# Node pipeline: the residual sums of the third and fourth layers move from SBUF into the convolution's PSUM bank, with the waits around them revised

A Trainium2 kernel in raw Bass, reviewed for correctness before it was run.

## The reference

~~~python
import numpy as np
import jax
import jax.numpy as jnp
def _softmax(x, axis=-1):
    return jax.nn.softmax(x, axis=axis)
def _gelu(x):
    return jax.nn.gelu(x, approximate=True)
def _silu(x):
    return jax.nn.silu(x)
def _sigmoid(x):
    return jax.nn.sigmoid(x)
def _layernorm(x, axis=-1, eps=1e-05):
    m = jnp.mean(x, axis=axis, keepdims=True)
    v = jnp.var(x, axis=axis, keepdims=True)
    return (x - m) / jnp.sqrt(v + eps)
def _scatter_add(tgt, idx, src, axis=0):
    return tgt.at[idx].add(src)
def _segment_sum(src, seg, n):
    return jax.ops.segment_sum(src, seg, n)
kernel_name = 'mk_gnn_preln_d4_gnn_r64_570b59'
def setup_inputs(seed: int=0):
    np.random.seed(seed)
    _w = jnp.asarray
    def _rec_inputs():
        import jax
        import jax.numpy as jnp
        _gk = jax.random.key(seed)
        x = -0.000202 + 1 * jax.random.normal(jax.random.fold_in(_gk, 1), (100000, 64), jnp.float32)
        src = jax.random.randint(jax.random.fold_in(_gk, 2), (25000,), 0, 100000, jnp.int32)
        dst = jax.random.randint(jax.random.fold_in(_gk, 3), (25000,), 0, 100000, jnp.int32)
        _o = jnp.argsort(dst, stable=True)
        src = src[_o]
        dst = dst[_o]
        edge_attr_32 = -9.77346e-05 + 0.999888 * jax.random.normal(jax.random.fold_in(_gk, 12), (25000, 32), jnp.float32)
        return (x, src, dst, edge_attr_32)
    x, src, dst, edge_attr_32 = _rec_inputs()
    def _L0_gnn_setup():
        import jax, jax.numpy as jnp
        import numpy as np
        N_NODES = 100000
        N_EDGES = 25000
        N_FEAT = 64
        E_FEAT = 32
        OUT_FEAT = 64
        def _xavier_normal(key, shape, gain):
            fan_out, fan_in = shape
            std = gain * np.sqrt(2.0 / (fan_in + fan_out))
            return jax.random.normal(key, shape, dtype=jnp.float32) * std
        key = jax.random.key(seed)
        ks = jax.random.split(key, 9)
        d_cat = 2 * N_FEAT + E_FEAT
        n_feat = jax.random.normal(ks[0], (N_NODES, N_FEAT), dtype=jnp.float32)
        e_feat = jax.random.normal(ks[1], (N_EDGES, E_FEAT), dtype=jnp.float32)
        src = jax.random.randint(ks[2], (N_EDGES,), 0, N_NODES, dtype=jnp.int32)
        dst = jax.random.randint(ks[3], (N_EDGES,), 0, N_NODES, dtype=jnp.int32)
        gain = np.sqrt(2.0)
        bound_msg = 1.0 / np.sqrt(d_cat)
        return {'n_feat': n_feat, 'e_feat': e_feat, 'src': src, 'dst': dst, 'W_msg_w': jax.random.uniform(ks[4], (OUT_FEAT, d_cat), jnp.float32, -bound_msg, bound_msg), 'W_msg_b': jax.random.uniform(ks[5], (OUT_FEAT,), jnp.float32, -bound_msg, bound_msg), 'W_w': _xavier_normal(ks[6], (2 * OUT_FEAT, d_cat), gain), 'W_b': jax.random.uniform(ks[7], (2 * OUT_FEAT,), jnp.float32, -bound_msg, bound_msg), 'a': _xavier_normal(ks[8], (2 * OUT_FEAT, 1), gain)}
    _L0_gnn_all = _L0_gnn_setup()
    _L0_gnn_in = {k: v for k, v in _L0_gnn_all.items() if k in ('W_msg_w', 'W_msg_b', 'W_w', 'W_b', 'a')}
    del _L0_gnn_all
    def _L1_gnn_setup():
        import jax, jax.numpy as jnp
        import numpy as np
        N_NODES = 100000
        N_EDGES = 25000
        D = 64
        key = jax.random.key(seed)
        k1, k2, k3, k4 = jax.random.split(key, 4)
        feat = jax.random.normal(k1, (N_NODES, D), dtype=jnp.float32)
        src = jax.random.randint(k2, (N_EDGES,), 0, N_NODES, dtype=jnp.int32)
        dst = jax.random.randint(k3, (N_EDGES,), 0, N_NODES, dtype=jnp.int32)
        bound = 1.0 / np.sqrt(D)
        fc_w = jax.random.uniform(k4, (D, D), dtype=jnp.float32, minval=-bound, maxval=bound)
        fc_b = jnp.zeros((D,), dtype=jnp.float32)
        return {'feat': feat, 'src': src, 'dst': dst, 'fc_w': fc_w, 'fc_b': fc_b}
    _L1_gnn_all = _L1_gnn_setup()
    _L1_gnn_in = {k: v for k, v in _L1_gnn_all.items() if k in ('fc_w', 'fc_b')}
    del _L1_gnn_all
    def _L2_gnn_setup():
        import jax, jax.numpy as jnp
        import numpy as np
        N_NODES = 50000
        N_EDGES = 12500
        D = 64
        def gcn_conv(x, W, b, src, dst, norm, num_nodes):
            h = x @ W
            msg = h[src] * norm[:, None]
            out = jax.ops.segment_sum(msg, dst, num_segments=num_nodes)
            return out + b
        key = jax.random.key(seed)
        k1, k2, k3, k4 = jax.random.split(key, 4)
        x = jax.random.normal(k1, (N_NODES, D), dtype=jnp.float32)
        edge_index = jax.random.randint(k2, (2, N_EDGES), 0, N_NODES, dtype=jnp.int64)
        W1 = jax.random.normal(k3, (D, D), dtype=jnp.float32) / np.sqrt(D)
        b1 = jnp.zeros((D,), dtype=jnp.float32)
        W2 = jax.random.normal(k4, (D, D), dtype=jnp.float32) / np.sqrt(D)
        b2 = jnp.zeros((D,), dtype=jnp.float32)
        return {'x': x, 'edge_index': edge_index, 'W1': W1, 'b1': b1, 'W2': W2, 'b2': b2}
    _L2_gnn_all = _L2_gnn_setup()
    _L2_gnn_in = {k: v for k, v in _L2_gnn_all.items() if k in ('W1', 'b1', 'W2', 'b2')}
    del _L2_gnn_all
    def _L3_gnn_setup():
        import jax, jax.numpy as jnp
        import numpy as np
        N_NODES = 100000
        def gcn_conv(x, src, dst, W, b):
            n = x.shape[0]
            xw = x @ W
            deg = jax.ops.segment_sum(jnp.ones_like(dst, dtype=xw.dtype), dst, num_segments=n)
            dinv = jnp.where(deg > 0, jax.lax.rsqrt(deg), 0.0)
            norm = dinv[src] * dinv[dst]
            out = jax.ops.segment_sum(norm[:, None] * xw[src], dst, num_segments=n)
            return out + b
        key = jax.random.key(seed)
        k1, k2, k3, k4, k5, k6 = jax.random.split(key, 6)
        d = 64
        E = 25000
        x = jax.random.normal(k1, (N_NODES, d), dtype=jnp.float32)
        edge_index = jax.random.randint(k2, (2, E), 0, N_NODES, dtype=jnp.int64)
        s = 1.0 / np.sqrt(d)
        W1 = jax.random.normal(k3, (d, d), dtype=jnp.float32) * s
        b1 = jax.random.normal(k4, (d,), dtype=jnp.float32) * 0.01
        W2 = jax.random.normal(k5, (d, d), dtype=jnp.float32) * s
        b2 = jax.random.normal(k6, (d,), dtype=jnp.float32) * 0.01
        return {'x': x, 'edge_index': edge_index, 'W1': W1, 'b1': b1, 'W2': W2, 'b2': b2}
    _L3_gnn_all = _L3_gnn_setup()
    _L3_gnn_in = {k: v for k, v in _L3_gnn_all.items() if k in ('W1', 'b1', 'W2', 'b2')}
    del _L3_gnn_all
    return {'x': x, 'src': src, 'dst': dst, 'edge_attr_32': edge_attr_32, 'L0_gnn_W_msg_w': _L0_gnn_in['W_msg_w'], 'L0_gnn_W_msg_b': _L0_gnn_in['W_msg_b'], 'L0_gnn_W_w': _L0_gnn_in['W_w'], 'L0_gnn_W_b': _L0_gnn_in['W_b'], 'L0_gnn_a': _L0_gnn_in['a'], 'L1_gnn_fc_w': _L1_gnn_in['fc_w'], 'L1_gnn_fc_b': _L1_gnn_in['fc_b'], 'L2_gnn_W1': _L2_gnn_in['W1'], 'L2_gnn_b1': _L2_gnn_in['b1'], 'L2_gnn_W2': _L2_gnn_in['W2'], 'L2_gnn_b2': _L2_gnn_in['b2'], 'L3_gnn_W1': _L3_gnn_in['W1'], 'L3_gnn_b1': _L3_gnn_in['b1'], 'L3_gnn_W2': _L3_gnn_in['W2'], 'L3_gnn_b2': _L3_gnn_in['b2']}
def reference(x, src, dst, edge_attr_32, L0_gnn_W_msg_w, L0_gnn_W_msg_b, L0_gnn_W_w, L0_gnn_W_b, L0_gnn_a, L1_gnn_fc_w, L1_gnn_fc_b, L2_gnn_W1, L2_gnn_b1, L2_gnn_W2, L2_gnn_b2, L3_gnn_W1, L3_gnn_b1, L3_gnn_W2, L3_gnn_b2):
    import jax
    import jax.numpy as jnp
    def _L0_gnn_ref(n_feat, e_feat, src, dst, W_msg_w, W_msg_b, W_w, W_b, a):
        import jax, jax.numpy as jnp
        import numpy as np
        N_NODES = 100000
        N_EDGES = 25000
        N_FEAT = 64
        E_FEAT = 32
        OUT_FEAT = 64
        def _xavier_normal(key, shape, gain):
            fan_out, fan_in = shape
            std = gain * np.sqrt(2.0 / (fan_in + fan_out))
            return jax.random.normal(key, shape, dtype=jnp.float32) * std
        feat_cat = jnp.concatenate([n_feat[src], n_feat[dst], e_feat], axis=1)
        w_feat = feat_cat @ W_w.T + W_b
        logits = jax.nn.leaky_relu(w_feat @ a[:, 0])
        seg_max = jax.ops.segment_max(logits, dst, num_segments=N_NODES)
        ex = jnp.exp(logits - seg_max[dst])
        seg_sum = jax.ops.segment_sum(ex, dst, num_segments=N_NODES)
        att = ex / seg_sum[dst]
        msg = feat_cat @ W_msg_w.T + W_msg_b
        agg = jax.ops.segment_sum(att[:, None] * msg, dst, num_segments=N_NODES)
        return jax.nn.relu(agg)
    def _L1_gnn_ref(feat, src, dst, fc_w, fc_b):
        import jax, jax.numpy as jnp
        import numpy as np
        N_NODES = 100000
        N_EDGES = 25000
        D = 64
        ones = jnp.ones((src.shape[0],), dtype=jnp.float32)
        out_deg = jnp.clip(jax.ops.segment_sum(ones, src, num_segments=N_NODES), 1.0)
        in_deg = jnp.clip(jax.ops.segment_sum(ones, dst, num_segments=N_NODES), 1.0)
        h = feat @ fc_w.T + fc_b
        h = h * (out_deg ** (-0.5))[:, None]
        agg = jax.ops.segment_sum(h[src], dst, num_segments=N_NODES)
        rst = agg * (in_deg ** (-0.5))[:, None]
        rst = rst + feat
        return rst
    def _L2_gnn_ref(x, edge_index, W1, b1, W2, b2):
        import jax, jax.numpy as jnp
        import numpy as np
        N_NODES = 50000
        N_EDGES = 12500
        D = 64
        def gcn_conv(x, W, b, src, dst, norm, num_nodes):
            h = x @ W
            msg = h[src] * norm[:, None]
            out = jax.ops.segment_sum(msg, dst, num_segments=num_nodes)
            return out + b
        num_nodes = x.shape[0]
        loops = jnp.arange(num_nodes, dtype=edge_index.dtype)
        src = jnp.concatenate([edge_index[0], loops])
        dst = jnp.concatenate([edge_index[1], loops])
        deg = jax.ops.segment_sum(jnp.ones_like(dst, dtype=x.dtype), dst, num_segments=num_nodes)
        dis = jnp.where(deg > 0, jax.lax.rsqrt(jnp.maximum(deg, 1.0)), 0.0)
        norm = dis[src] * dis[dst]
        out = gcn_conv(x, W1, b1, src, dst, norm, num_nodes)
        out = jax.nn.relu(out)
        out = jnp.where(out >= 0, out, 0.1 * out)
        out = gcn_conv(out, W2, b2, src, dst, norm, num_nodes)
        out = out + x
        return out
    def _L3_gnn_ref(x, edge_index, W1, b1, W2, b2):
        import jax, jax.numpy as jnp
        import numpy as np
        N_NODES = 100000
        def gcn_conv(x, src, dst, W, b):
            n = x.shape[0]
            xw = x @ W
            deg = jax.ops.segment_sum(jnp.ones_like(dst, dtype=xw.dtype), dst, num_segments=n)
            dinv = jnp.where(deg > 0, jax.lax.rsqrt(deg), 0.0)
            norm = dinv[src] * dinv[dst]
            out = jax.ops.segment_sum(norm[:, None] * xw[src], dst, num_segments=n)
            return out + b
        n = x.shape[0]
        loops = jnp.arange(n, dtype=edge_index.dtype)
        src = jnp.concatenate([edge_index[0], loops])
        dst = jnp.concatenate([edge_index[1], loops])
        out = jax.nn.relu(gcn_conv(x, src, dst, W1, b1))
        out = gcn_conv(out, src, dst, W2, b2)
        return jax.nn.relu(out + x)
    edge_index = jnp.stack([src, dst])
    h = jnp.maximum(_layernorm(x, axis=-1), 0.0)
    x = x + _L0_gnn_ref(h, edge_attr_32, src, dst, L0_gnn_W_msg_w, L0_gnn_W_msg_b, L0_gnn_W_w, L0_gnn_W_b, L0_gnn_a)
    h = jnp.maximum(_layernorm(x, axis=-1), 0.0)
    x = x + _L1_gnn_ref(h, src, dst, L1_gnn_fc_w, L1_gnn_fc_b)
    h = jnp.maximum(_layernorm(x, axis=-1), 0.0)
    x = x + _L2_gnn_ref(h, edge_index, L2_gnn_W1, L2_gnn_b1, L2_gnn_W2, L2_gnn_b2)
    h = jnp.maximum(_layernorm(x, axis=-1), 0.0)
    x = x + _L3_gnn_ref(h, edge_index, L3_gnn_W1, L3_gnn_b1, L3_gnn_W2, L3_gnn_b2)
    return x
_drawn_inputs = setup_inputs
def setup_inputs(seed=0):
    import zlib
    import numpy as np
    out = dict(_drawn_inputs(seed))
    spreads = {'L1_gnn_fc_b': (0.0, 0.348), 'L2_gnn_b1': (0.0, 0.32), 'L2_gnn_b2': (0.0, 0.1)}
    factors = {'L0_gnn_W_msg_b': 3.227,
     'L0_gnn_W_w': 39.896,
     'L0_gnn_W_b': 200.0,
     'L0_gnn_a': 3.972,
     'L3_gnn_b1': 23.899,
     'L3_gnn_b2': 21.596}
    for name, (base, spread) in spreads.items():
        noise = np.random.default_rng([zlib.crc32(name.encode()), seed]).standard_normal(out[name].shape)
        drawn = base * np.exp(spread * noise) if base else spread * noise
        out[name] = jnp.asarray(drawn.astype(out[name].dtype))
    for name, factor in factors.items():
        out[name] = (out[name] * factor).astype(out[name].dtype)
    return out
~~~

## The kernel before

This version passed the check below.

Parts that the change does not touch are left out, as marked.

~~~python
from contextlib import ExitStack
import concourse.bass as bass
from concourse import mybir
from concourse.alu_op_type import AluOpType as ALU
F32 = mybir.dt.float32
F16 = mybir.dt.float16
I32 = mybir.dt.int32
U8 = mybir.dt.uint8
ACT = mybir.ActivationFunctionType
AX = mybir.AxisListType
P = 128
N = 100000
E = 25000
F = 64
EF = 32
HQ = 98
TILES = 2 * HQ
HE = HQ * P
EPAD = TILES * P
COLS = TILES * F
ROWS = HE // 256
KP = 64 + ROWS
GP = 4
GROUPS = -(-HQ // GP)
W = GP * P
GT = 4
UR = 1024
NODE_UNITS = -(-N // UR)
HI = 128
LO = 784
HALF = LO // 2
EPS = 1e-5
FAR = 1e30
NOWHERE = float(1 << 20)
BEYOND = 32768.0
LEAD = 12
SHARED = 8
XRING = 4
EARLY = 24
LOCALS = GROUPS
UNITS = LOCALS + NODE_UNITS
LOOK_FRONT = 8
LOOK_SOFT = 14
LOOK_PACE = 8
STAGES = "ABCDEF"
NORMS = "ABD"
TICKS = UNITS + 7
SHARE = dict(A=1.0, B=0.72, C=1.0, D=0.72, E=1.0, F=1.05)
GAP = dict(A=2, B=2, C=2, D=2, E=2, F=0)
QUIET = dict(A=3, B=3, C=3, D=3, E=3, F=4)
# ... lines 51 to 61 left out
ORDER = [(st, g) for st in STAGES for g in range(GROUPS)]
TICKS_OF = node_ticks(ORDER)
AHEAD = [t for (st, g), ticks in zip(ORDER, TICKS_OF) for t in ticks if st in "BD" and LOCALS <= t < UNITS]
AHEAD = AHEAD[:len(AHEAD) // 2 * 2]
def own_norm(t):
    return LOCALS <= t < UNITS and t not in AHEAD
def norms_until(t):
    return sum(own_norm(u) for u in range(t))
def pairs_of(g):
    return min(GP, HQ - g * GP)
def need(eng, sem, value, cap=None):
    if isinstance(value, int):
        if value <= 0:
# ... lines 75 to 90 left out
def one(name, ctx, nc):
    sem = nc.alloc_semaphore(name)
# ... lines 93 to 106 left out
def build(nc, A, out):
    with ExitStack() as top:
        def sb(name, shape, dt=F32, ctx=top):
            return ctx.enter_context(nc.sbuf_tensor(name, shape, dt))
        def dram(name, shape, dt=F32):
            return nc.dram_tensor(name, shape, dt).ap()
        bank = [top.enter_context(nc.psum_tensor(f"bank{i}", [P, 512], F32)) for i in range(8)]
        C = dict(
            ident=sb("ident", [P, P]), center=sb("center", [P, P]), mean=sb("mean", [P, P]),
            eps=sb("eps", [P, 1]), wconv=sb("wconv", [P, 4, P]), bias=sb("bias", [P, 4]),
            fc=sb("fc", [P, P]), brow=sb("brow", [2, P]), halves=sb("halves", [2, P]),
            src=sb("src_i", [P, TILES], I32), scat=sb("scat_i", [P, TILES], I32), addr=sb("addr_i", [P, TILES], I32),
# ... lines 119 to 123 left out
        D = dict(
# ... lines 125 to 128 left out
            rows=[dram(f"slot_rows{i}", (P, COLS)) for i in range(5)],
            res=[dram(f"res{i}", (P, COLS)) for i in range(4)], h3=dram("h3_rows", (P, COLS)))
        K = dict(nc=nc, A=A, out=out, bank=bank, C=C, D=D, sb=sb)
        with ExitStack() as early:
# ... lines 133 to 148 left out
def index_phase(K, outer):
    nc, A, C, D, bank = K["nc"], K["A"], K["C"], K["D"], K["bank"]
    H = dict(
# ... lines 152 to 159 left out
    with Phase(nc) as ctx:
        def sb(name, shape, dt=F32):
            return ctx.enter_context(nc.sbuf_tensor(name, shape, dt))
# ... lines 163 to 189 left out
        with nc.Block() as block:
            NE = 4 + 4 + 1
            NW = 8 + 8 + 2 + 2 + 12 + 2 + 2
# ... lines 193 to 328 left out
            def _(sp):
# ... lines 330 to 359 left out
                for i, name in enumerate(bc):
                    for h in range(2):
                        if i < 4:
                            load(C["bias"][h * F:h * F + F, i:i + 1], A[name].rearrange("(f o) -> f o", o=1))
                        else:
                            load(C["brow"][h:h + 1, h * F:h * F + F], A[name].rearrange("(o f) -> o f", o=1))
# ... lines 366 to 451 left out
def front_phase(K, H):
    nc, A, C, D, bank = K["nc"], K["A"], K["C"], K["D"], K["bank"]
    n, un = GROUPS, len(AHEAD) // 2
    R, RH, XR = 4, 16, XRING
    with Phase(nc) as ctx:
        ctx.phase_sems.extend(H["held"])
        def sb(name, shape, dt=F32):
            return ctx.enter_context(nc.sbuf_tensor(f"fr_{name}", shape, dt))
# ... lines 460 to 467 left out
        h1T, hdT, eT = sb("h1T", [P, W]), sb("hdT", [P, W]), sb("eT", [F, W])
        x2 = sb("x2", [P, 2, W])
        xu, ucent, usq = sb("xu", [P, 3, 2 * W]), sb("ucent", [P, 2 * W]), sb("usq", [P, 2 * W])
        uvar, ulnv, urstd = (sb(a, [P, 16]) for a in ("uvar", "ulnv", "urstd"))
        mean, factor, umean, ufactor = (bank[5][:, 16 * i:16 * i + 16] for i in range(4))
        edge, logit = sb("edge", [P, 2, W // 2]), sb("logit", [2, 2, W])
        s = sems(nc, ctx, "fr", "zeroed hot far hot_d counted tabled logged rooted stored looked kx2:2 kxd:4 kh:2 x2 edges:2 "
                 "mean cent squared var lnv rstd factor hh h1_t hd_t e_t h1T hdT e0T e1T msg logits msg_out logit_out klog:2 "
                 "u_in:3 u_kept:3 umean ucent usq uvar ulnv urstd ufactor uh u_x2")
# ... lines 477 to 498 left out
        with nc.Block() as block:
            @block.sync
            def _(sp):
# ... lines 502 to 519 left out
                def load_units(g):
                    if g >= 3:
                        sp.wait_ge(s["u_kept"][g % 3], g // 3 * 16)
                    for j in range(2):
                        first = min((AHEAD[2 * g + j] - LOCALS) * UR, N - UR)
                        sp.dma_start(unit_rows(xu[:, g % 3, j * W:j * W + W]),
                                     A["x"][first:first + UR, :].rearrange("(p r) f -> p r f", r=UR // P)) \
# ... lines 527 to 530 left out
                def keep_rows(g):
                    k, w = g % XR, w_of(g)
                    sp.wait_ge(s["xd_in"][k], landed(g))
                    sp.dma_start(of_group(D["res"][0], g), xin[:, k, w:2 * w]).then_inc(s["kxd"][k], 16)
                def keep_h(g):
                    sp.wait_ge(s["hh"], g + 1)
                    sp.dma_start(of_group(D["local"][0], g), hh[:, g % 2, 0:w_of(g)]).then_inc(s["kh"][g % 2], 16)
                    sp.wait_ge(s["x2"], g + 1)
                    sp.dma_start(of_group(D["lx"], g), x2[:, g % 2, 0:w_of(g)]).then_inc(s["kx2"][g % 2], 16)
                def keep_logits(g):
                    sp.wait_ge(s["logit_out"], g + 1)
# ... lines 542 to 578 left out
            def _(gp):
                bound, bound_t = limit(gp, "x_limit", N), limit(gp, "table_limit", HI * LO)
                for i in range(EARLY, 2 * TILES):
                    g = i // (4 * GP)
                    if i % (4 * GP) == 0 and g >= XR:
                        gp.wait_ge(s["x2"], g - XR + 1)
                        gp.wait_ge(s["kxd"][g % XR], g // XR * 16)
                    fetch_node_rows(gp, A, C, H, bound, i)
# ... lines 587 to 659 left out
            def _(act):
                act.preload_act_table_set("natural_log_exp_and_others")
                def hot_d(t):
                    k, c = t % RH, slice(t, t + 1)
                    if t >= 2:
                        act.wait_ge(s["hot_d"], 2 * t - 2)
                    act.activation(d_far[:, t % 2, :], H["io"][:, 0:HI], ACT.Square, bias=H["dhi"][:, c]) \
                        .then_inc(s["far"], 1)
                    act.wait_ge(s["far"], t + 1)
                    if t >= RH:
                        act.wait_ge(s["counted"], t - RH + 1)
                    for a, weight in ((d_h1, H["w1"]), (d_h2, H["w2"])):
                        act.activation(a[:, k, :], d_far[:, t % 2, :], ACT.Relu, bias=weight[:, c], scale=-BEYOND) \
                            .then_inc(s["hot_d"], 1)
                def copies(g):
# ... lines 675 to 683 left out
                def deviations(g):
# ... lines 685 to 689 left out
                    act.wait_ge(s["var"], g + 1)
                    act.activation(lnv[:, 0:t], var[:, 0:t], ACT.Ln, bias=C["eps"][:, 0:1], scale=1.0 / F) \
                        .then_inc(s["lnv"], 1)
                    act.wait_ge(s["lnv"], g + 1)
# ... lines 694 to 697 left out
                def unit_deviations(g):
                    act.wait_ge(s["uvar"], g + 1)
                    act.activation(ulnv[:, :], uvar[:, :], ACT.Ln, bias=C["eps"][:, 0:1], scale=1.0 / F) \
                        .then_inc(s["ulnv"], 1)
                    act.wait_ge(s["ulnv"], g + 1)
                    act.activation(urstd[:, :], ulnv[:, :], ACT.Exp, scale=-0.5).then_inc(s["urstd"], 1)
                def outputs(g):
                    k, w = g % 2, w_of(g)
                    act.wait_ge(s["logits"], g + 1)
                    if g >= 2:
                        act.wait_ge(s["klog"][k], g // 2 * 32)
                    act.activation(logit[:, k, 0:w], bank[6][0:2, 0:w], ACT.Identity, bias=C["c0"][0:2, 0:1]) \
                        .then_inc(s["logit_out"], 1)
                    act.wait_ge(s["msg"], g + 1)
                    act.activation(of_group(C["keep"], g), bank[7][:, 0:w], ACT.Identity, bias=C["bmsg"][:, 0:1]) \
                        .then_inc(s["msg_out"], 1)
                for t in range(LEAD + SHARED // 2):
# ... lines 715 to 734 left out
            def _(v):
# ... lines 736 to 758 left out
                def variance(g):
                    v.wait_ge(s["squared"], g + 1)
                    v.tensor_reduce(var[:, 0:2 * tiles(g)], rows3(square, g), AX.X, ALU.add).then_inc(s["var"], 1)
                def normalise(g):
                    k = g % 2
                    v.wait_ge(s["rstd"], g + 1)
# ... lines 765 to 773 left out
                    if g >= 2:
                        v.wait_ge(s["kx2"][k], g // 2 * 16)
                    v.tensor_tensor(x2[:, k, 0:w_of(g)], xin[:, g % XR, 0:w_of(g)], hh[:, k, 0:w_of(g)], ALU.add) \
                        .then_inc(s["x2"], 1)
                def unit_center(g):
                    x = unit_rows(xu[:, g % 3, :])
# ... lines 780 to 798 left out
                for t in range(n + 1):
# ... lines 800 to 813 left out
                    if t < n:
                        normalise(t)
                    if t < un:
                        unit_variance(t)
# ... lines 818 to 823 left out
def softmax_phase(K):
    nc, C, D, bank = K["nc"], K["C"], K["D"], K["bank"]
    with Phase(nc) as ctx:
        def sb(name, shape, dt=F32):
            return ctx.enter_context(nc.sbuf_tensor(f"sm_{name}", shape, dt))
# ... lines 829 to 938 left out
LOCAL_ROWS = (1, 3, 2, 4)
class Nodes:
    def __init__(self, K, ctx):
        def sb(name, r, shape=W):
            return ctx.enter_context(K["nc"].sbuf_tensor(f"node_{name}", [P, r, shape], F32))
        self.x_in, self.x2, self.res, self.x3 = sb("x_in", 3), sb("x2", 2), sb("res", 2), sb("x3", 3)
        self.h1, self.cent = sb("h1", 1), sb("cent", 1)
        self.h = {2: sb("h2", 2), 3: sb("h3", 2)}
        self.act = {2: sb("act2", 1), 3: sb("act3", 1)}
        self.y, self.x4, self.rows = sb("y", 1), sb("x4", 2), sb("rows", 4)
        self.square, self.std = sb("square", 3), sb("std", 2)
        self.mean, self.var, self.lnv, self.rstd = (sb(a, 1, 8) for a in ("mean", "var", "lnv", "rstd"))
        self.s = sems(K["nc"], ctx, "node", "loaded:3 turned x2 res x3 y x4 outT out_rows stored:4 centered:n "
                      "squared:n var:n std:n rstd:n h:n conv1:n act:n conv2:n local_t:4 local_rows:4 mean1 cent1 x2_rows")
    def rows_of(self, a, u):
        first = min((u - LOCALS) * UR, N - UR)
        return a[first:first + UR, :].rearrange("(p r) f -> p r f", r=UR // P)
    def loads(self, u):
        return 16 * (u // 3 + 1)
def node_sync(K, nd, sp):
    s, n, D = nd.s, UNITS, K["D"]
    def load(u):
        need(sp, s["turned"], u - 2)
        if u < LOCALS:
            w = pairs_of(u) * P
            sp.dma_start(nd.x_in[:, u % 3, 0:w], D["lx"][:, u * W:u * W + w]).then_inc(s["loaded"][u % 3], 16)
        elif u in AHEAD:
            at = AHEAD.index(u) * W
            sp.dma_start(nd.x_in[:, u % 3, :], D["nx"][:, at:at + W]).then_inc(s["loaded"][u % 3], 16)
        else:
            sp.dma_start(nd.x_in[:, u % 3, :].rearrange("p (r f) -> p r f", f=F), nd.rows_of(K["A"]["x"], u)) \
                .then_inc(s["loaded"][u % 3], 16)
    def keep_local(kind, u):
        w = pairs_of(u) * P
        sp.wait_ge(s["local_rows"][kind], u + 1)
        sp.dma_start(D["local"][LOCAL_ROWS[kind]][:, u * W:u * W + w], nd.rows[:, kind, 0:w]) \
            .then_inc(s["stored"][kind], 16)
    def write(u):
        i = u - LOCALS
        sp.wait_ge(s["out_rows"], i + 1)
        if u == n - 1:
            sp.wait_ge(s["stored"][(i - 1) % 4], 16 * (LOCALS + (i - 1) // 4 + 1))
        sp.dma_start(nd.rows_of(K["out"], u), nd.rows[:, i % 4, :].rearrange("p (r f) -> p r f", f=F)) \
            .then_inc(s["stored"][i % 4], 16)
    def keep(t):
        if 0 <= t - 4 < LOCALS:
            keep_local(0, t - 4)
            keep_local(2, t - 4)
        if 0 <= t - 6 < LOCALS:
            keep_local(1, t - 6)
            keep_local(3, t - 6)
    def tick(t):
        if t + 2 < n:
            load(t + 2)
        if LOCALS <= t - 7 < n:
            write(t - 7)
    return load, keep, tick
def node_tensor(K, nd, pe):
    s, n, C, bank = nd.s, UNITS, K["C"], K["bank"]
    def local(u):
        return 0 <= u < LOCALS
    def node(u):
        return LOCALS <= u < n
    def turn(src, sem):
        for j in range(GT):
            last = pe.transpose(bank[0][:, j * P:j * P + P], src[:, j * P:j * P + P], C["ident"][:, :])
        last.then_inc(sem, 1)
    def center(i, src, ready, u):
        pe.wait_ge(ready, u + 1)
        need(pe, s["h"][i], u)
        pe.matmul(bank[i][:, :], C["center"][:, :], src, start=True, stop=True).then_inc(s["centered"][i], 1)
    def variance(i, u):
        pe.wait_ge(s["squared"][i], u + 1)
        pe.matmul(bank[4][:, :], C["mean"][:, :], nd.square[:, i - 1, :], start=True, stop=True) \
            .then_inc(s["var"][i], 1)
    def conv1(i, u):
        pe.wait_ge(s["h"][i], u + 1)
        pe.matmul(bank[5 if i == 2 else 1][:, :], C["wconv"][:, 2 * i - 4, :], nd.h[i][:, u % 2, :], start=True, stop=True) \
            .then_inc(s["conv1"][i], 1)
    def conv2(i, u):
        pe.wait_ge(s["act"][i], u + 1)
        pe.matmul(bank[5 if i == 2 else 1][:, :], C["wconv"][:, 2 * i - 3, :], nd.act[i][:, 0, :], start=True, stop=True) \
            .then_inc(s["conv2"][i], 1)
    def first(t):
        if 0 <= t - 3 < n:
            need(pe, s["x3"], t - 3)
            conv1(2, t - 3)
        if 0 <= t - 2 < n:
            need(pe, s["std"][3], min(t - 4, n))
            need(pe, s["std"][2], t - 2)
            variance(2, t - 2)
        if local(t - 3):
            if local(t - 6):
                pe.wait_ge(s["local_rows"][3], t - 5)
            elif local(t - 4):
                pe.wait_ge(s["local_rows"][2], t - 3)
            else:
                pe.wait_ge(s["x2"], t - 1)
            turn(nd.h[2][:, (t - 3) % 2, :], s["local_t"][0])
    def second(t):
        if node(t - 6):
            if t - 2 < n:
                pe.wait_ge(s["x2"], t - 1)
            else:
                pe.wait_ge(s["out_rows"], t - 6 - LOCALS)
            pe.wait_ge(s["x4"], t - 5 - LOCALS)
            turn(nd.x4[:, (t - 6) % 2, :], s["outT"])
        if 0 <= t - 5 < n:
            if node(t - 6):
                pe.wait_ge(s["y"], t - 5 - LOCALS)
            need(pe, s["act"][3], t - 5)
            conv1(3, t - 5)
        if 0 <= t - 4 < n:
            need(pe, s["std"][2], min(t - 1, n))
            need(pe, s["std"][3], t - 4)
            variance(3, t - 4)
        if local(t - 5):
            if local(t - 3):
                pe.wait_ge(s["local_rows"][0], t - 2)
            else:
                pe.wait_ge(s["local_rows"][3], t - 5)
            turn(nd.h[3][:, (t - 5) % 2, :], s["local_t"][1])
        if 0 <= t - 3 < n:
            conv2(2, t - 3)
        if 0 <= t - 1 < n:
            u = t - 1
            if node(t - 6):
                pe.wait_ge(s["out_rows"], t - 5 - LOCALS)
            elif local(t - 5):
                pe.wait_ge(s["local_rows"][1], t - 4)
            elif local(t - 3):
                pe.wait_ge(s["local_rows"][0], t - 2)
            elif local(t - 6):
                pe.wait_ge(s["local_rows"][3], t - 5)
            elif t >= 2:
                pe.wait_ge(s["x2"], t - 1)
            if not own_norm(u):
                pe.wait_ge(s["loaded"][u % 3], nd.loads(u))
            else:
                pe.wait_ge(s["x2_rows"], norms_until(u) + 1)
            turn(nd.x_in[:, u % 3, :], s["turned"])
        if node(t - 5):
            conv2(3, t - 5)
    def third(t):
        if 0 <= t - 3 < n:
            center(3, nd.x3[:, (t - 3) % 3, :], s["x3"], t - 3)
        if local(t - 3):
            pe.wait_ge(s["x2"], t)
            turn(nd.act[2][:, 0, :], s["local_t"][2])
        if 0 <= t - 1 < n:
            center(2, nd.x2[:, (t - 1) % 2, :], s["x2"], t - 1)
        if local(t - 5):
            if local(t - 3):
                pe.wait_ge(s["local_rows"][2], t - 2)
            else:
                pe.wait_ge(s["x2"], t)
            pe.wait_ge(s["act"][3], t - 4)
            turn(nd.act[3][:, 0, :], s["local_t"][3])
    return first, second, third
def node_scalar(K, nd, act):
    s, n, C, bank = nd.s, UNITS, K["C"], K["bank"]
    def local(u):
        return 0 <= u < LOCALS
    def log_var(i, u):
        act.wait_ge(s["var"][i], u + 1)
        need(act, s["h"][i], u)
        act.activation(nd.std[:, i - 2, :], bank[4][:, :], ACT.Ln, bias=C["eps"][:, 0:1]) \
            .then_inc(s["std"][i], 1)
    def deviation(i, u):
        act.wait_ge(s["std"][i], u + 1)
        act.activation(nd.std[:, i - 2, :], nd.std[:, i - 2, :], ACT.Exp, scale=-0.5).then_inc(s["rstd"][i], 1)
    def relu(i, u):
        act.wait_ge(s["conv1"][i], u + 1)
        if local(u - 1):
            act.wait_ge(s["local_t"][i], u)
        if u > 0 and i == 2:
            act.wait_ge(s["conv2"][2], u)
        elif u > LOCALS:
            act.wait_ge(s["conv2"][3], u - LOCALS)
        act.activation(nd.act[i][:, 0, :], bank[5 if i == 2 else 1][:, :], ACT.Relu, bias=C["bias"][:, 2 * i - 4:2 * i - 3]) \
            .then_inc(s["act"][i], 1)
    def squares(i, u):
        act.wait_ge(s["centered"][i], u + 1)
        need(act, s["var"][i], u)
        act.activation(nd.square[:, i - 1, :], bank[i][:, :], ACT.Square).then_inc(s["squared"][i], 1)
    def row_squares(u):
        act.wait_ge(s["cent1"], norms_until(u) + 1)
        act.activation(nd.square[:, 0, :], nd.cent[:, 0, :], ACT.Square).then_inc(s["squared"][1], 1)
    def row_deviation(u):
        i = norms_until(u)
        act.wait_ge(s["var"][1], i + 1)
        act.activation(nd.lnv[:, 0, :], nd.var[:, 0, :], ACT.Ln, bias=C["eps"][:, 0:1], scale=1.0 / F) \
            .then_inc(s["std"][1], 1)
        act.wait_ge(s["std"][1], i + 1)
        act.activation(nd.rstd[:, 0, :], nd.lnv[:, 0, :], ACT.Exp, scale=-0.5).then_inc(s["rstd"][1], 1)
    def local_copy(kind, u):
        act.wait_ge(s["local_t"][kind], u + 1)
        need(act, s["stored"][kind], u * 16)
        act.activation(nd.rows[:, kind, :], bank[0][:, :], ACT.Copy).then_inc(s["local_rows"][kind], 1)
    def begin(t):
        if 0 <= t - 3 < n:
            relu(2, t - 3)
        if 0 <= t - 2 < n:
            log_var(2, t - 2)
    def rest(t):
        if local(t - 3):
            local_copy(0, t - 3)
        if 0 <= t - 2 < n:
            deviation(2, t - 2)
        if LOCALS <= t - 6 < n:
            i = t - 6 - LOCALS
            act.wait_ge(s["outT"], i + 1)
            act.wait_ge(s["stored"][i % 4], 16 * (LOCALS + i // 4))
            act.activation(nd.rows[:, i % 4, :], bank[0][:, :], ACT.Copy).then_inc(s["out_rows"], 1)
        if 0 <= t - 5 < n:
            relu(3, t - 5)
        if 0 <= t - 4 < n:
            log_var(3, t - 4)
        if local(t - 5):
            local_copy(1, t - 5)
        if 0 <= t - 4 < n:
            deviation(3, t - 4)
        if own_norm(t):
            row_squares(t)
        if 0 <= t - 1 < n:
            u = t - 1
            act.wait_ge(s["turned"], u + 1)
            need(act, s["centered"][2], u - 1)
            need(act, s["res"], u - 1)
            act.activation(nd.x2[:, u % 2, :], bank[0][:, :], ACT.Copy).then_inc(s["x2"], 1)
        if 0 <= t - 3 < n:
            squares(3, t - 3)
        if own_norm(t):
            row_deviation(t)
        if local(t - 3):
            local_copy(2, t - 3)
        if 0 <= t - 1 < n:
            squares(2, t - 1)
        if local(t - 5):
            local_copy(3, t - 5)
    return begin, rest
def node_vector(K, nd, v):
    s, n, C, bank = nd.s, UNITS, K["C"], K["bank"]
    def rows3(a):
        return a.rearrange("p (t f) -> p t f", f=F)
    def wide(col):
        return col[:, 0, :].rearrange("p (t o) -> p t o", o=1).broadcast_to([P, 8, F])
    def normalise(i, u):
        v.wait_ge(s["rstd"][i], u + 1)
        h = nd.h[i][:, u % 2, :]
        need(v, s["conv1"][i], u - 1)
        if 0 <= u - 2 < LOCALS:
            v.wait_ge(s["local_t"][i - 2], u - 1)
        v.scalar_tensor_tensor(h, bank[i][:, :], 0.0, nd.std[:, i - 2, :], ALU.max, ALU.mult).then_inc(s["h"][i], 1)
        return h
    def head(t):
        if own_norm(t):
            i, x = norms_until(t), rows3(nd.x_in[:, t % 3, :])
            v.wait_ge(s["loaded"][t % 3], nd.loads(t))
            v.tensor_reduce(nd.mean[:, 0, :], x, AX.X, ALU.add).then_inc(s["mean1"], 1)
            v.wait_ge(s["mean1"], i + 1)
            v.scalar_tensor_tensor(rows3(nd.cent[:, 0, :]), wide(nd.mean), -1.0 / F, x, ALU.mult, ALU.add) \
                .then_inc(s["cent1"], 1)
    def tail(t):
        if 0 <= t - 2 < n:
            u = t - 2
            h = normalise(2, u)
            v.wait_ge(s["h"][2], u + 1)
            v.wait_ge(s["x2"], u + 1)
            v.tensor_tensor(nd.res[:, u % 2, :], nd.x2[:, u % 2, :], h, ALU.add).then_inc(s["res"], 1)
        if 0 <= t - 3 < n:
            u = t - 3
            v.wait_ge(s["conv2"][2], u + 1)
            v.wait_ge(s["res"], u + 1)
            need(v, s["centered"][3], u - 2)
            v.scalar_tensor_tensor(nd.x3[:, u % 3, :], bank[5][:, :], C["bias"][:, 1:2], nd.res[:, u % 2, :],
                                   ALU.add, ALU.add).then_inc(s["x3"], 1)
        if 0 <= t - 4 < n:
            normalise(3, t - 4)
        if own_norm(t):
            v.wait_ge(s["squared"][1], norms_until(t) + 1)
            v.tensor_reduce(nd.var[:, 0, :], rows3(nd.square[:, 0, :]), AX.X, ALU.add).then_inc(s["var"][1], 1)
        if LOCALS <= t - 5 < n:
            u, i = t - 5, t - 5 - LOCALS
            v.wait_ge(s["conv2"][3], i + 1)
            v.wait_ge(s["h"][3], u + 1)
            v.scalar_tensor_tensor(nd.y[:, 0, :], bank[1][:, :], C["bias"][:, 3:4], nd.h[3][:, u % 2, :],
                                   ALU.add, ALU.add).then_inc(s["y"], 1)
            v.wait_ge(s["y"], i + 1)
            v.wait_ge(s["x3"], u + 1)
            need(v, s["outT"], i - 1)
            v.scalar_tensor_tensor(nd.x4[:, u % 2, :], nd.y[:, 0, :], 0.0, nd.x3[:, u % 3, :],
                                   ALU.max, ALU.add).then_inc(s["x4"], 1)
        if own_norm(t):
            i = norms_until(t)
            v.wait_ge(s["rstd"][1], i + 1)
            v.scalar_tensor_tensor(rows3(nd.h1[:, 0, :]), rows3(nd.cent[:, 0, :]), 0.0, wide(nd.rstd),
                                   ALU.max, ALU.mult).then_inc(s["h"][1], 1)
            v.wait_ge(s["h"][1], i + 1)
            v.tensor_tensor(nd.x_in[:, t % 3, :], nd.x_in[:, t % 3, :], nd.h1[:, 0, :], ALU.add) \
                .then_inc(s["x2_rows"], 1)
    return head, tail
def main_phase(K):
    nc, A, C, D, bank = K["nc"], K["A"], K["C"], K["D"], K["bank"]
    R = 4
    with Phase(nc) as ctx:
        def sb(name, r, shape=W):
            return ctx.enter_context(nc.sbuf_tensor(f"mn_{name}", [P, r, shape], F32))
        nd = Nodes(K, ctx)
        ring, aux, rin = sb("ring", R), sb("aux", 2), sb("rin", 3)
        scaled, fcol = sb("scaled", 1), sb("fcol", 2)
        kv = ctx.enter_context(nc.sbuf_tensor("mn_kv", [2, 2, W], F32))
        total, h = sb("total", 2), sb("h", 2)
        mixed, cent, part, square, x = sb("mixed", 1), sb("cent", 2), sb("part", 1), sb("square", 1), sb("x", 3)
        mean, var, lnv, rstd = (sb(a, r, 8) for a, r in (("mean", 1), ("var", 1), ("lnv", 1), ("rstd", 2)))
        tmp = sb("tmp", 1, 2)
        pad, scales, sums = sb("pad", 2, P), sb("scales", 1, 256), sb("sums", 1, 256)
        val, none, partn, hi = (sb(a, 1, TILES) for a in ("val", "none", "partn", "hi"))
        vi = ctx.enter_context(nc.sbuf_tensor("mn_vi", [P, TILES], I32))
        wi = ctx.enter_context(nc.sbuf_tensor("mn_wi", [P, TILES], I32))
        carry = ctx.enter_context(nc.sbuf_tensor("mn_carry", [1, P], F32))
        final = ctx.enter_context(nc.sbuf_tensor("mn_final", [1, P], F32))
        unit = ctx.enter_context(nc.sbuf_tensor("mn_unit", [1, 1], F32))
        keep = C["keep"]
        s = sems(nc, ctx, "mn", "filled:4 kv_in:2 aux_in:2 res_in:3 x_kept:3 fetched:4 gs turned total joined fcol_in:2 scaled product "
                 "mixed back part x mean cent squared var lnv rstd h row res stored h_kept:2 sent looked late late_pe so_kept")
        def w_of(g):
            return pairs_of(g) * P
        def tiles(g):
            return 2 * pairs_of(g)
        def rows3(a, g):
            return a[:, 0:w_of(g)].rearrange("p (t f) -> p t f", f=F)
        def of_group(a, g):
            return a[:, g * W:g * W + w_of(g)]
        def group3(a, g):
            return of_group(a, g).rearrange("p (t f) -> p t f", f=F)
        def wide(col, g, at=0):
            return col[:, at:at + tiles(g)].rearrange("p (t o) -> p t o", o=1).broadcast_to([P, tiles(g), F])
        def scale(col, g):
            return wide(col, g, 2 * GP * g)
        def flat(a):
            return a.rearrange("p (t f) -> (p t) f", f=F)
        n = GROUPS
        order, ticks = ORDER, TICKS_OF
        late_looks = TILES - LOOK_FRONT - LOOK_SOFT
        mark = {}
        def at(st, g):
            return STAGES.index(st) * n + g
        def norm_at(st, g):
            return NORMS.index(st) * n + g
        def x_at(st, g):
            return "ABDF".index(st) * n + g
        def evicted(eng, st, g):
            if st in "CE":
                eng.wait_ge(s["row"], at(st, g) - n + 1)
            elif st == "B":
                eng.wait_ge(s["part"], g + 1)
            else:
                eng.wait_ge(s["x"], x_at(st, g) + 1)
        def turn(i, first):
            return (i - first) // R + 1
        def gathers(i):
            return 16 * sum(tiles(j % n) for j in range(n, i + 1) if j % R == i % R)
        def fcol_uses(i):
            return sum(1 for j in range(i + 1) if j % 2 == i % 2 and order[j][0] != "B")
        def h_uses(i, k):
            return sum(1 for j in range(i) if j % 2 == k and order[j][0] in "AD")
        with nc.Block() as block:
            @block.vector
            def _(v):
                def gather_sum(st, g):
                    i = at(st, g)
                    k = i % R
                    w = w_of(g)
                    here = ring[:, k, 0:w]
                    if st == "A":
                        v.wait_ge(s["fcol_in"][i % 2], 32 * fcol_uses(i))
                        v.tensor_tensor(here, of_group(keep, g), fcol[:, i % 2, 0:w], ALU.mult).then_inc(s["gs"], 1)
                        return
                    v.wait_ge(s["fetched"][k], gathers(i))
                    if st == "B":
                        v.tensor_tensor(rows3(ring[:, k, :], g), rows3(ring[:, k, :], g), scale(C["osc"], g), ALU.mult) \
                            .then_inc(s["gs"], 1)
                    else:
                        v.tensor_tensor(here, here, of_group(keep, g), ALU.add).then_inc(s["gs"], 1)
                def scan(st, g):
                    i = at(st, g)
# ... lines 1326 to 1400 left out
                def variance(st, g):
                    v.wait_ge(s["squared"], norm_at(st, g) + 1)
                    v.tensor_reduce(var[:, 0, 0:tiles(g)], rows3(square[:, 0, :], g), AX.X, ALU.add) \
                        .then_inc(s["var"], 1)
                def normalise(st, g):
                    i = norm_at(st, g)
                    w = w_of(g)
# ... lines 1408 to 1417 left out
                    if st != "D":
                        v.tensor_tensor(x[:, i % 3, 0:w], x[:, i % 3, 0:w], hb[:, 0:w], ALU.add).then_inc(s["res"], 1)
                done, asked = [0], [0]
                def link(ins):
# ... lines 1422 to 1468 left out
                for i, (st, g) in enumerate(order):
# ... lines 1470 to 1481 left out
                    if st in "BD" and g > 0:
                        normalise(st, g - 1)
                    if st == "A" and g > 1:
                        normalise(st, g - 2)
                    if g == n - 1:
                        if st == "A":
                            normalise(st, g - 1)
                        finish(st, g)
                        if st in NORMS:
                            variance(st, g)
                            normalise(st, g)
                        if st == "A":
                            late()
# ... lines 1495 to 1499 left out
            def _(sp):
                def fill(st, g):
# ... lines 1502 to 1510 left out
                    if layer and g == 0:
                        kind = LOCAL_ROWS.index(layer)
                        sp.wait_ge(nd.s["stored"][kind], 16 * LOCALS)
                    sp.dma_start(ring[:, k, 0:w_of(g)], of_group(D["local"][layer], g)).then_inc(s["filled"][k], 16)
                def fill_kv(st, g):
# ... lines 1516 to 1532 left out
                def fill_late(st, g):
# ... lines 1534 to 1536 left out
                    if st in "ABDF":
# ... lines 1538 to 1544 left out
                        if st != "A":
                            last = r - n
                            sp.wait_ge(s["x_kept"][last % 3], 16 * (last // 3 + 1))
                        sp.dma_start(rin[:, r % 3, 0:w_of(g)], of_group(D["res"]["ABDF".index(st)], g)) \
                            .then_inc(s["res_in"][r % 3], 16)
                def store(st, g):
# ... lines 1551 to 1559 left out
                    if st in NORMS:
# ... lines 1561 to 1563 left out
                        else:
                            sp.wait_ge(s["res"], r + 1)
                        sp.dma_start(of_group(D["res"][NORMS.index(st) + 1], g), x[:, r % 3, 0:w_of(g)]) \
                            .then_inc(s["x_kept"][r % 3], 16)
                    if st == "D":
# ... lines 1569 to 1611 left out
            def _(gp):
# ... lines 1613 to 1643 left out
                for k in range(4):
                    gp.wait_ge(nd.s["stored"][k], 16 * (LOCALS + (NODE_UNITS - k + 3) // 4))
                for g in range(n):
                    send(g)
                gp.wait_ge(s["sent"], 16 * TILES)
            @block.tensor
            def _(pe):
                weights = dict(B=C["fc"][:, :], C=C["wconv"][:, 0, :], D=C["wconv"][:, 1, :], E=C["wconv"][:, 2, :],
                               F=C["wconv"][:, 3, :])
# ... lines 1653 to 1732 left out
            def _(act):
# ... lines 1734 to 1739 left out
                def deviation(i, g):
                    act.wait_ge(s["var"], i + 1)
                    act.activation(lnv[:, 0, 0:tiles(g)], var[:, 0, 0:tiles(g)], ACT.Ln, bias=C["eps"][:, 0:1],
                                   scale=1.0 / F).then_inc(s["lnv"], 1)
                    act.wait_ge(s["lnv"], i + 1)
                    act.activation(rstd[:, i % 2, 0:tiles(g)], lnv[:, 0, 0:tiles(g)], ACT.Exp, scale=-0.5) \
                        .then_inc(s["rstd"], 1)
                def mix(i, st, g):
# ... lines 1748 to 1751 left out
                    else:
                        act.activation(mixed[:, 0, 0:w], bank[6][:, 0:w], ACT.Relu if st in "CE" else ACT.Identity,
                                       bias=C["bias"][:, layer:layer + 1]).then_inc(s["mixed"], 1)
                for i, (st, g) in enumerate(order):
                    if st == "A" and g > 0:
# ... lines 1757 to 1775 left out
_INS = ["x", "src", "dst", "edge_attr_32", "L0_gnn_W_msg_w", "L0_gnn_W_msg_b", "L0_gnn_W_w", "L0_gnn_W_b",
        "L0_gnn_a", "L1_gnn_fc_w", "L1_gnn_fc_b", "L2_gnn_W1", "L2_gnn_b1", "L2_gnn_W2", "L2_gnn_b2",
        "L3_gnn_W1", "L3_gnn_b1", "L3_gnn_W2", "L3_gnn_b2"]
def kernel(**inputs):
# ... lines 1780 to 1785 left out
    for name in _INS:
        a = _np.ascontiguousarray(inputs[name])
        arrays[f"in_{name}_dram"] = a
        args[name] = nc.dram_tensor(f"in_{name}_dram", a.shape, _mybir.dt.from_np(a.dtype),
                                    kind="ExternalInput").ap()
    out = nc.dram_tensor("out_0_dram", (N, F), F32, kind="ExternalOutput").ap()
# ... lines 1792 to 1795 left out
~~~

## The change

The change takes two-SBUF-operand work off the Vector engine in the per-node pipeline. The second convolution's result, its bias and the normalised input are now summed in place in `bank[5]` and `bank[1]`. A following instruction then adds `x2`, or applies the relu and adds `x3`. Each Vector instruction in these two steps then has one PSUM input and one SBUF tensor input, which should leave the read interface shared with GpSimd free. The waits that release the PSUM banks and the `x2` slots now follow the new last readers.

~~~diff
--- before.py
+++ after.py
@@ -1044,9 +1044,9 @@
             pe.wait_ge(s["x4"], t - 5 - LOCALS)
             turn(nd.x4[:, (t - 6) % 2, :], s["outT"])
         if 0 <= t - 5 < n:
             if node(t - 6):
-                pe.wait_ge(s["y"], t - 5 - LOCALS)
+                pe.wait_ge(s["x4"], t - 5 - LOCALS)
             need(pe, s["act"][3], t - 5)
             conv1(3, t - 5)
         if 0 <= t - 4 < n:
             need(pe, s["std"][2], min(t - 1, n))
@@ -1163,9 +1163,9 @@
         if 0 <= t - 1 < n:
             u = t - 1
             act.wait_ge(s["turned"], u + 1)
             need(act, s["centered"][2], u - 1)
-            need(act, s["res"], u - 1)
+            need(act, s["x3"], u - 1)
             act.activation(nd.x2[:, u % 2, :], bank[0][:, :], ACT.Copy).then_inc(s["x2"], 1)
         if 0 <= t - 3 < n:
             squares(3, t - 3)
         if own_norm(t):
@@ -1200,20 +1200,19 @@
             v.scalar_tensor_tensor(rows3(nd.cent[:, 0, :]), wide(nd.mean), -1.0 / F, x, ALU.mult, ALU.add) \
                 .then_inc(s["cent1"], 1)
     def tail(t):
         if 0 <= t - 2 < n:
-            u = t - 2
-            h = normalise(2, u)
-            v.wait_ge(s["h"][2], u + 1)
-            v.wait_ge(s["x2"], u + 1)
-            v.tensor_tensor(nd.res[:, u % 2, :], nd.x2[:, u % 2, :], h, ALU.add).then_inc(s["res"], 1)
+            normalise(2, t - 2)
         if 0 <= t - 3 < n:
             u = t - 3
             v.wait_ge(s["conv2"][2], u + 1)
+            v.wait_ge(s["h"][2], u + 1)
+            v.scalar_tensor_tensor(bank[5][:, :], bank[5][:, :], C["bias"][:, 1:2], nd.h[2][:, u % 2, :],
+                                   ALU.add, ALU.add).then_inc(s["res"], 1)
             v.wait_ge(s["res"], u + 1)
+            v.wait_ge(s["x2"], u + 1)
             need(v, s["centered"][3], u - 2)
-            v.scalar_tensor_tensor(nd.x3[:, u % 3, :], bank[5][:, :], C["bias"][:, 1:2], nd.res[:, u % 2, :],
-                                   ALU.add, ALU.add).then_inc(s["x3"], 1)
+            v.tensor_tensor(nd.x3[:, u % 3, :], bank[5][:, :], nd.x2[:, u % 2, :], ALU.add).then_inc(s["x3"], 1)
         if 0 <= t - 4 < n:
             normalise(3, t - 4)
         if own_norm(t):
             v.wait_ge(s["squared"][1], norms_until(t) + 1)
@@ -1221,14 +1220,14 @@
         if LOCALS <= t - 5 < n:
             u, i = t - 5, t - 5 - LOCALS
             v.wait_ge(s["conv2"][3], i + 1)
             v.wait_ge(s["h"][3], u + 1)
-            v.scalar_tensor_tensor(nd.y[:, 0, :], bank[1][:, :], C["bias"][:, 3:4], nd.h[3][:, u % 2, :],
+            v.scalar_tensor_tensor(bank[1][:, :], bank[1][:, :], C["bias"][:, 3:4], nd.h[3][:, u % 2, :],
                                    ALU.add, ALU.add).then_inc(s["y"], 1)
             v.wait_ge(s["y"], i + 1)
             v.wait_ge(s["x3"], u + 1)
             need(v, s["outT"], i - 1)
-            v.scalar_tensor_tensor(nd.x4[:, u % 2, :], nd.y[:, 0, :], 0.0, nd.x3[:, u % 3, :],
+            v.scalar_tensor_tensor(nd.x4[:, u % 2, :], bank[1][:, :], 0.0, nd.x3[:, u % 3, :],
                                    ALU.max, ALU.add).then_inc(s["x4"], 1)
         if own_norm(t):
             i = norms_until(t)
             v.wait_ge(s["rstd"][1], i + 1)
~~~

## The check

The check is the build for the chip, then a run in the instruction-level simulator with its race detector on. The run must end, and the outputs must be finite and agree with the reference within bounds. The ways it can end:

A. it passes
B. a data race: two accesses to the same memory (SBUF, PSUM or DRAM) that nothing orders, a PSUM bank conflict among them
C. a semaphore race: a wait that different increments can meet, or an increment or clear that is not ordered with a wait and can change what the wait sees
D. deadlock or hang: instructions wait on each other for ever, whether the build finds the cycle, the simulator stops, or the run times out
E. NaN or inf turns up in an output or on the way
F. wrong values: finite, but they differ from the reference by more than the check allows
G. a read of memory that was never written or still holds another tile's data, or an access out of bounds
H. the build refuses the kernel: no space, an operand or instruction that the hardware rules do not allow, or a check of the builder such as low-precision accumulation
I. the chip stops the program with an error

## The review, before the run

**`bank[5]` (layer 2).** The sequence is `conv1(2,u)`, `relu(2,u)`, `conv2(2,u)`, then the new Vector read-modify-write, then the Vector read into `x3`.
- The first Vector step waits `conv2[2] >= u+1`. The second waits `res >= u+1`, so the in-place write has landed before it is read.
- The next PE write is `conv1(2,u+1)` at tick u+4. It is guarded by `need(pe, s["x3"], t - 3)`, which is u+1, so it follows the last read.
- Both matmuls use `start=True, stop=True`, so Vector writes to the bank cannot leak into an accumulation.

**`bank[1]` (layer 3).** Its lifetime now runs to `x4`.
- `conv1(3,t-5)` waits `x4 >= t-5-LOCALS`, which is the count after unit t-6. The old `y` wait would have been one instruction too early.
- The output turn in `second(t)` already waits for the same value, so no new blocking arises there.
- At the first node unit (25) `node(t-6)` is false. Vector has not touched the bank by then, and the `act[3]` wait covers the relu read.

**`x2`, two slots.** This is the riskiest place. The Vector reader moved from tick u+2 to tick u+3, the tick in which ACT refills the slot.
- ACT writes unit u'=t-1 after `need(act, s["x3"], u - 1)`, so `x3` of unit u'-2 is complete. That unit is the slot's previous owner.
- The PE reader is still covered by `centered[2]`.
- The Vector read itself waits `x2 >= u+1`.

**Deadlock from that wait.** ACT at tick t now waits for `x3(t-3)`, made in the same tick's `tail(t)`.
- `x3(t-3)` needs `conv2(2,t-3)`, which PE issues in `second(t)` before the turn that raises `turned` for t-1.
- It also needs `normalise(2,t-2)`, whose `deviation(2,t-2)` precedes the copy in `rest(t)`.
- Its other needs are `x2(t-3)` from tick t-2 and `centered[3]` for unit t-6. None of these depends on `x2(t-1)`.
- ACT's very next node instruction, `squares(3,t-3)`, already needed `center(3,t-3)` and so `x3(t-3)`. The main-phase interleave therefore gains no new cycle through later ACT work.
- PE waits for `x2 >= t` only after `center(3,t-3)` in `third(t)`, or later.
- At t=2 the needed value is 0 and is skipped. At t=3 it is 1, and `x3(0)` is made in that tick.

**`h[2]`, two slots.** `normalise(2,t-2)` now runs before the residual reads `h[2]` of unit t-3, but the two use opposite slots. Unit u+2 overwrites the slot one tick later, after Vector has waited `res >= u+1`. The PE readers are still covered by `conv1[2]` and `local_t[0]`. The read has `h[2] >= u+1`.

**`h[3]`, `x3`, `x4`.** The slot order is unchanged. `x4` still waits `y`, `x3` and `outT`.

**Dropped edges.** Vector no longer waits `x2 >= t-1` at tick t.
- The single-slot `var`, `cent`, `rstd` and `h1` do not lean on that wait. They are ordered by `squared[1]`, `rstd[1]`, `h[1]` and ACT program order.
- The ACT and PE waits were only strengthened.

**Counts.** `res` and `x3`, and for the node units `y` and `x4`, still rise once per unit, all from Vector. The `x2` copy asks for at most n-2 of `x3`, which reaches n.

**Operand rules.** Each new instruction has exactly one PSUM tensor input, and the PSUM outputs are fp32. The Trainium skill's page "PSUM — Partial Sum Buffer" allows one PSUM tensor input per VectorE instruction and 4-byte writes. In-place addresses coincide exactly. `nd.res` and `nd.y` stay allocated but idle, so space is unchanged.

**Numerics.** `(conv2 + b + h) + x2` is the same sum as before in another fp32 order. `max(conv2 + b + h, 0) + x3` is unchanged. No new uninitialised bytes are read.

The place that deserves the least trust is the `x2` refill wait on ACT. The count and the dependency order both close.

Chances: A 92%, B 3%, C 0.5%, D 2%, E 0.5%, F 0.5%, G 0.5%, H 1%, I 0%.

Forecast: A.

## The result

The version passed the check.

## An earlier try

An earlier version of this change failed with a data race:

~~~text
RaceCondition: Single-core race (core 0)
READ(node_x2) without proper synchronization with prior op WRITE(node_x2) which is Activation instruction #864, but this READ is only synchronized with Activation instructions through #863.
Prior Instruction I-23146 : ACT Activation wait:S[node_res]>=1 out=[dt.float32@node_x2_set:[[1024, 128], [1, 512]]] in=[dt.float32@bank0_set:[[512, 128], [1, 512]], 0, 1, 0] func=ActivationFunctionType.Copy  update:S[node_x2]++1
Current Instruction I-7004 : DVE TensorTensor wait:S[node_x2]>=1 out=[dt.float32@node_x3_set:[[1536, 128], [1, 512]]] in=[dt.float32@bank5_set:[[512, 128], [1, 512]], dt.float32@node_x2_set:[[1024, 128], [1, 512]]] op=AluOpType.add  update:S[node_x3]++1
~~~

From that version to this one:

~~~diff
--- before.py
+++ after.py
@@ -1158,19 +1158,19 @@
             local_copy(1, t - 5)
         if 0 <= t - 4 < n:
             deviation(3, t - 4)
         if own_norm(t):
             row_squares(t)
         if 0 <= t - 1 < n:
             u = t - 1
             act.wait_ge(s["turned"], u + 1)
             need(act, s["centered"][2], u - 1)
-            need(act, s["res"], u - 1)
+            need(act, s["x3"], u - 1)
             act.activation(nd.x2[:, u % 2, :], bank[0][:, :], ACT.Copy).then_inc(s["x2"], 1)
         if 0 <= t - 3 < n:
             squares(3, t - 3)
         if own_norm(t):
             row_deviation(t)
         if local(t - 3):
             local_copy(2, t - 3)
         if 0 <= t - 1 < n:
             squares(2, t - 1)
~~~

## Which parts matter

Each of these was run through the same check:

- the change without its part at lines 1048 to 1048 (from `pe.wait_ge(s["y"], t - 5 - LOCALS)`) of the kernel before: passed the check
- the change without its part at lines 1204 to 1208 (from `u = t - 2`) of the kernel before: failed with a data race ("RaceCondition: Single-core race (core 0) / READ(bank5) without proper synchronization with prior op WRITE(bank5) which is DVE instruction #1046, but this READ is only synchronized with DVE instructions through #1044. / Prior Instruction I-7007 : DVE TensorScalarPtr wait:S[node_h2]>=1 out=[dt.float32@bank5_set:[[512, 128], [1, 512]]] in=[dt.float32@bank5_set:[[512, 128], [1, 512]], dt.float32@bias_set+1:[[4, 128], [1, 1]], dt.float32@node_h2_set:[[1024, 128], [1, 512]]] op0=AluOpType.add reverse0=False op1=AluOpType.add reverse1=False apply_transpose=Fals")
- the change without its part at lines 1212 to 1215 (from `v.wait_ge(s["res"], u + 1)`) of the kernel before: deadlocked ("DeadlockException: Deadlock detected! / simulate(): machine quiescent with 21 timeline(s) still parked — deadlock: /   core 0 I-12388: parked on SemWait { wait: SyncWait { sync_type: semaphore, id: 148, ant_name: Some("node_local_rows2"), wait_mode: sem_ge_imm, wait_value: Some(1), wait_reg: None }, receive_overhead_ns: 0 }")

## Why

**The `x2` refill decides this change.** `nd.x2` has two slots. The last Vector reader of unit u used to be the instruction that raised `res`. It is now `v.tensor_tensor(nd.x3[:, u % 3, :], bank[5][:, :], nd.x2[:, u % 2, :], ALU.add)`, which raises `x3`. In the present version `need(act, s["x3"], u - 1)` stands before ACT's copy, so ACT fills unit u only after `x3` of unit u-2, the previous owner of that slot.

The earlier try differs in that line alone: it kept `need(act, s["res"], u - 1)`. The report fits by count. The write waits `S[node_res]>=1`, so u-1 = 1 and the copy is for unit 2, slot 0. The read waits `S[node_x2]>=1`, so it is unit 0, slot 0. `res` of unit 0 now comes from the in-place sum in `bank[5]`, which does not read `x2`. The copy was therefore free while the read was still due.

**The stronger wait closes no cycle.** In tick t ACT waits for `x3` of unit t-3.
- Vector makes it after `conv2(2, t - 3)`. PE issues that in `second(t)` before the turn that raises `turned` for unit t-1.
- The other needs of `x3(t-3)` do not depend on the copy of unit t-1.
- `squares(3, t - 3)`, the next node instruction on ACT, already depended on `x3(t-3)` through `center(3, ...)`.

**`bank[5]`: write, then read, on one engine.** The in-place instruction raises `res`, and `v.wait_ge(s["res"], u + 1)` holds the next instruction. This needs exactly one `res` increment per unit.
- In the run without lines 1204 to 1208, the old `nd.res` instruction still raised `res` a tick earlier, beside the new one. The wait could be met before the in-place write, and the check reported a race on `bank5`.
- Afterwards `need(pe, s["x3"], t - 3)` keeps `conv1(2, ...)` of the next unit off the bank until `x3` has read it.

**The producer of `res` is needed too.** In the run without lines 1212 to 1215, on the direct reading of that range, both producers of `res` are gone.
- Vector in `tail(3)` then stands at `v.wait_ge(s["res"], u + 1)` with u = 0, ahead of the write of `x3`.
- ACT in `rest(3)` stands at the copy of unit 2, which needs `x3` of 1. That copy precedes `local_copy(2, 0)` in code.
- So `local_rows[2]` never reaches 1, the value on which the printed timeline is parked. Only that one of the 21 timelines is printed, so the rest of the chain is read from the code.

**`bank[1]`.** `conv1(3, t - 5)` now waits for `x4`, but the run with the old `y` wait also passed. Earlier in `second(t)`, under the same condition `node(t - 6)`, PE already executes `pe.wait_ge(s["x4"], t - 5 - LOCALS)`. The edited line is redundant in this code.

**`h[2]` and numerics.** `h[2]` of unit u is read one tick later than before. `normalise(2, u + 2)` refills that slot a tick after that, behind `res >= u+1` on the same engine. The sum keeps the same terms in another fp32 order, and each new instruction has one PSUM tensor input.

**Not settled.** No run shows whether the change is faster. No run removes only the `x2` wait in the `x3` step, or only the `h[2]` wait before the in-place sum.

## On a chip

The pass says nothing about the gain: the Trainium skill's "VectorE: DVE Perf Modes" gives PSUM-source Vector work a higher fixed cost (120 cycles against 58), so the relief on the port shared with GpSimd may or may not pay, and no timing is shown. For correctness on a chip nothing beyond the simulator run is shown; "PSUM — Partial Sum Buffer" says two engines on one bank and quadrant at once raise an error, so the longer Vector use of `bank[5]` and `bank[1]` rests on the `x3` and `x4` waits in the code.

## The review in hindsight

The forecast was right. The deciding step was the one on "`x2`, two slots": it noticed that the Vector reader had moved to the tick in which ACT refills the slot, then matched `need(act, s["x3"], u - 1)` to the slot's previous owner. The earlier try failed at exactly that wait. The deadlock step then closed the price of the stronger wait by tracing that the needs of `x3(t-3)` do not include the copy of unit t-1, and that `squares(3,t-3)` already carried the same dependency.

There is one overstatement. Under `bank[1]` the review says "The old `y` wait would have been one instruction too early." Taken alone that wait is one instruction early, but the run that kept it passed. The review's next bullet names the reason, the `x4` wait before the output turn, but uses it only to rule out new blocking. Both waits sit under `node(t - 6)` in the same PE program, the turn's first, so that edit did not carry correctness.

The count of `res`, "once per unit, all from Vector", was stated in one line. The run without lines 1204 to 1208 shows how much hung on it.

## What to carry to other kernels

When a change moves the last read of a ring slot to a later instruction, check that each refill of the slot is ordered after the new last reader, by its own wait or by another one; a semaphore that keeps its name may now mark a step that no longer reads the slot. When an increment is reassigned from one instruction to another, check that exactly one remains per trip: in the runs here two gave a race and, on the direct reading, none gave a deadlock. Before calling a wait essential, look for an equal wait earlier in the same engine's program under the same condition.
